# A change to a kernel

A Trainium2 kernel in raw Bass. Each change is traced through the code before it is run; then its result is given, and at the end why.

## The inputs

From the reference program:

~~~python
kernel_name = 'mk_gnn_preln_d2_gnn_r32_5d701c'
~~~

The reference program's inputs, by name, type and shape:

~~~text
x: float32 [3125, 160]
src: int32 [53125]
dst: int32 [53125]
edge_attr_16: float32 [53125, 16]
edge_attr_4: float32 [53125, 4]
node_vec1: float32 [3125, 1]
L0_gnn_gamma_s: float32 [64]
L0_gnn_beta_s: float32 [64]
L0_gnn_gamma_v: float32 [32]
L0_gnn_Ws_src: float32 [64, 64]
L0_gnn_Wv_src: float32 [32, 32]
L0_gnn_Ws_dst: float32 [64, 64]
L0_gnn_Wv_dst: float32 [32, 32]
L0_gnn_W_rbf: float32 [16, 224]
L0_gnn_W_alpha: float32 [96, 64]
L0_gnn_alpha_dot: float32 [1, 4, 16]
L0_gnn_Ws_val: float32 [96, 64]
L0_gnn_Wv_val: float32 [128, 32]
L0_gnn_Wg: float32 [64, 32]
L0_gnn_w2_ss: float32 [64]
L0_gnn_w2_sv: float32 [64]
L0_gnn_w2_vs: float32 [32]
L0_gnn_w2_vv0: float32 [32]
L0_gnn_w2_vv1: float32 [32]
L0_gnn_Ws_vlin: float32 [96, 64]
L0_gnn_Wv_vlin: float32 [128, 32]
L0_gnn_Wps: float32 [64, 64]
L0_gnn_Wpv: float32 [32, 32]
L1_gnn_wm000: float32 [64, 1, 64]
L1_gnn_wm011: float32 [64, 1, 32]
L1_gnn_wm101: float32 [32, 1, 32]
L1_gnn_wm110: float32 [32, 1, 64]
L1_gnn_lm0: float32 [64, 64]
L1_gnn_lm1: float32 [32, 32]
L1_gnn_wu000: float32 [64, 64, 64]
L1_gnn_wu011: float32 [64, 32, 32]
L1_gnn_wu101: float32 [32, 64, 32]
L1_gnn_wu110: float32 [32, 32, 64]
L1_gnn_lu0: float32 [64, 64]
L1_gnn_lu1: float32 [32, 32]
~~~

## The kernel

This version passes the check below. Parts that the changes do not touch are left out, as marked.

~~~python
from contextlib import ExitStack
import concourse.bass as bass
from concourse import mybir
F32 = mybir.dt.float32
BF16 = mybir.dt.bfloat16
I32 = mybir.dt.int32
ALU = mybir.AluOpType
ACT = mybir.ActivationFunctionType
AX = mybir.AxisListType
N, E = 3125, 53125
CS, CV = 64, 32
D = CS + 3 * CV
H = 4
# ... lines 14 to 17 left out
T = 4
# ... lines 19 to 23 left out
LOW = -1.0e30
EPS = 1e-5
S2, S3 = 2.0 ** -0.5, 3.0 ** -0.5
R96 = 96.0 ** -0.5
K0, K1 = (CS * CS + CV * CV) ** -0.5, (2 * CS * CV) ** -0.5
Q = 128
EP = 53248
GE = EP // (T * Q)
WE = T * Q
TB = 8 * T
NBATCH = GE // 8
LAG = 9
PAY = 26
Y_AT, R_AT, DST_AT, POS_AT, RANK_AT = 2, 6, 23, 24, 25
HI, LO = 49, 64
# ... lines 39 to 45 stand in the diff
RUNS = ((V2, 3 * CV), (V1, 2 * CV + CS), (SC, 2 * CV + CS), (V0, 2 * CV + CS))
U_AT = (0, 96, 224, 352)
UW = 480
SUMS = [(2 * p + t, c) for p in range(T // 2) for c in range(4) for t in range(2)]
SUM_NO = {s: n for n, s in enumerate(SUMS)}
# ... lines 51 to 53 left out
        self.sem, self.per = sem, per
# ... lines 55 to 68 left out
    def back(self, n):
        return Group(self.i, self.off - n, self.stride, self.end)
# ... lines 71 to 76 left out
def wait(eng, event, g, k=None):
    if not g.exists():
        return
    if isinstance(event, Ring):
        eng.wait_ge(event.of(g), event.value(g))
    else:
        eng.wait_ge(event.sem, event.value(g, k))
class Count:
    def __init__(self, sem, step=1):
        self.sem, self.step, self.n = sem, step, 0
    def __call__(self, ins):
        self.n += self.step
        ins.then_inc(self.sem, self.step)
        return self.n
    def wait(self, eng, n=None):
        eng.wait_ge(self.sem, self.n if n is None else n)
def build(nc, x, src, dst, edge4, edges, dst_at, w, out):
    ctx = ExitStack()
    with ctx:
        def sb(name, shape, dt=F32):
# ... lines 97 to 99 left out
        def event(name, per=1):
            return Event(sem(name), per)
# ... lines 102 to 105 left out
        def dram(name, shape, dt=F32):
# ... lines 107 to 114 left out
        ps = ctx.enter_context(nc.psum_tensor("ps", [128, 8, 512], F32))
        xs = sb("xs", [P, NT, D])
        hs = sb("hs", [P, NT, D])
        ident = sb("ident", [128, 128])
        before = sb("before", [128, 128])
        first_row = sb("first_row", [128, 128])
        places = sb("places", [128, 128])
        after = sb("after", [HI, HI])
# ... lines 123 to 128 left out
        def part(width, dt=F32):
            a = cut["at"]
            cut["at"] = a + width
            assert cut["at"] <= 42000, cut["at"]
            v = room[:, a:a + width]
            return v if dt == F32 else v.bitcast(dt)
# ... lines 135 to 147 left out
        cut["at"] = 0
        e_pay = [part(T * PAY).rearrange("p (t c) -> p t c", t=T) for _ in range(4)]
        g_src = [part(T * D) for _ in range(2)]
# ... lines 151 to 158 stand in the diff
        sg = part(WE)
        tg = part(WE)[0:96]
        gv = part(WE)[0:96]
        ht = [part(T * HW).rearrange("p (t c) -> p t c", t=T) for _ in range(8)]
        logit_all = part(H * TB)
        logit = logit_all.rearrange("p (h t) -> p h t", h=H)
        rank_all = part(H * TB)
        ranks_of = rank_all.rearrange("p (h t) -> p h t", h=H)
        rank = rank_all[:, 0:TB]
# ... lines 168 to 173 left out
        b_logit, b_rank = part(128), part(128)
        b_gap = part(129)
        b_fore, b_back = part(128), part(128)
        b_row = part(512)[0:1]
# ... lines 178 to 182 left out
        b_into = part(2 * H * TB)[0:1].rearrange("p (k c) -> p k c", k=2)
        b_rest = part(2 * H)[0:1].rearrange("p (k h) -> p k h", k=2)
        b_was = part(1)[0:1]
        b_carry = part(2 + H)
        b_max = part(128)
        b_rank0 = part(TB)
        b_prev0 = part(1)
        place = part(TB)
        hop = part(TB)
        rank0_i = part(TB, I32)
# ... lines 193 to 199 stand in the diff
        wG = part(96)
        wLr = part(H)
        wUg, wUs = part(UW), part(CS + CV)
# ... lines 203 to 245 left out
        def norm(dve, dv, raw, res, c, root, relu, stat, tmp, var_ready, std_ready):
# ... lines 247 to 257 left out
            nc.vector.tensor_scalar(stat[:, 3, :], stat[:, 2, :], 1.0 / c, EPS, ALU.mult, ALU.add).then_inc(var_ready, 1)
# ... lines 259 to 286 left out
        def turn(pe, j, tile, taken, turned, kept):
# ... lines 288 to 290 left out
            nc.tensor.transpose(ps[:, b, 0:P], tile[b][:, 0:128], ident[0:P, 0:P]).then_inc(turned.sem, 1)
            nc.tensor.transpose(ps[0:32, b, 128:128 + P], tile[b][:, 128:D], ident[0:P, 0:P]).then_inc(turned.sem, 1)
# ... lines 293 to 304 left out
        with nc.Block() as block:
            @block.sync
            def _(sp):
# ... lines 308 to 313 left out
                ld = lambda a, b: weights_loaded(sp.dma_start(a, b, allow_slow_non_contiguous=True))
                for k, (ws, wv) in enumerate(((w["Ws_src"], w["Wv_src"]), (w["Ws_dst"], w["Wv_dst"]))):
                    ld(wA[V0:V0 + 32, k * D + V0:k * D + V0 + 32], wv)
                    ld(wA[V1:V1 + 32, k * D + V1:k * D + V1 + 32], wv)
                    ld(wA[SC:SC + 64, k * D + SC:k * D + SC + 64], ws)
                    ld(wB[0:32, k * D + V2:k * D + V2 + 32], wv)
                Wr = w["W_rbf"]
                r_ss, r_sv = Wr[:, 0:64], Wr[:, 64:128]
# ... lines 322 to 345 stand in the diff
                    for r in (0, CS):
                        ld(wLr[r + h * CS // H:r + (h + 1) * CS // H, h:h + 1], a)
                Wh, Wl = w["Wv_vlin"], w["Ws_vlin"]
                for k, to in ((2, 0), (0, 1), (1, 2)):
                    ld(wUg[32 * k:32 * k + 32, to * CV:(to + 1) * CV], Wh[64:96, :])
                for j, (s_at, plus, minus) in enumerate(((32, 0, 96), (0, 64, 96), (64, 0, 32))):
                    a, b, at = (j + 1) % 3, (j + 2) % 3, U_AT[1 + j]
                    ld(wUg[32 * j:32 * j + 32, at + s_at:at + s_at + CS], Wl[64:96, :])
                    ld(wUg[32 * b:32 * b + 32, at + plus:at + plus + CV], Wh[96:128, :])
# ... lines 355 to 363 left out
                sp.dma_start(sums.rearrange("(p j) c -> p j c", p=P), zero_row.unsqueeze(1).broadcast_to([P, SLOTS // P, SW])).then_inc(tables_stored, 16)
# ... lines 365 to 372 left out
            def _(pool):
# ... lines 374 to 377 left out
                nc.gpsimd.memset(ident[:, :], 0.0).then_inc(pool_step, 1)
                nc.gpsimd.memset(before[:, :], 1.0).then_inc(pool_step, 1)
                nc.gpsimd.memset(first_row[:, :], 1.0).then_inc(pool_step, 1)
# ... lines 381 to 399 left out
            def _(dve):
# ... lines 401 to 436 left out
                nc.vector.scalar_tensor_tensor(n_rank, n_base[:, LO:2 * LO], -float(NOWHERE), n_there,
                                               ALU.add, ALU.mult).then_inc(base_made, 1)
# ... lines 439 to 455 left out
                nc.vector.tensor_scalar(stat[:, 3, :], stat[:, 2, :], 1.0 / CV, EPS, ALU.mult, ALU.add).then_inc(var_ready, 1)
# ... lines 457 to 459 left out
                dv(nc.vector.tensor_tensor(tmp[:, :, 0:3 * CV], vec,
                                           stat[:, 5, :].unsqueeze(2).broadcast_to([P, NT, 3 * CV]), ALU.mult))
                dv.wait(dve)
                for o, i in to_rows(nn, tmp[:, :, 0:3 * CV]):
                    nc.vector.tensor_tensor(o, i, row(2 * CS, 2 * CS + CV), ALU.mult).then_inc(nn_ready, 1)
                dve.wait_ge(weights_loaded.sem, weights_loaded.n)
                sc = []
                mul = lambda ap, f, g=None: sc.append(
# ... lines 468 to 477 stand in the diff
                mul(wUs[64:128, CS:CS + CV], w2col[64:128, 4:5], 0.5)
                mul(wUg[0:96, 0:96], w2col[0:96, 0:1], 0.5)
                for j, (s_at, plus, minus) in enumerate(((32, 0, 96), (0, 64, 96), (64, 0, 32))):
                    a, b, at = (j + 1) % 3, (j + 2) % 3, U_AT[1 + j]
                    for r, c, n, k, f in ((j, s_at, CS, 1, 0.5 * S3), (b, plus, CV, 2, 0.5 * S2), (a, minus, CV, 2, -0.5 * S2)):
                        mul(wUg[32 * r:32 * r + 32, at + c:at + c + n], w2col[32 * r:32 * r + 32, k:k + 1], f)
                for ins in sc:
                    ins.then_inc(weights_scaled, 1)
# ... lines 486 to 501 left out
            def _(pe):
                pe.wait_ge(consts_made, 8)
                def tally(c):
# ... lines 505 to 508 left out
                    for t in range(16):
                        begin = isinstance(c.i, int) and c.off == 0 and t == 0
                        ins = nc.tensor.matmul(ps[0:HI, 4, 0:LO], oh[:, t, :], ol[:, t, :], start=begin, stop=True,
                                               skip_group_check=True)
                    ins.then_inc(many_added.sem, 1)
# ... lines 514 to 518 left out
                def body(j, new, old):
# ... lines 520 to 522 left out
                    if old:
# ... lines 524 to 527 left out
                        for a in (V2, D + V2):
                            ins = nc.tensor.matmul(o[:, a:a + CV], nB[g.b][0:32, 0:P], wB[0:32, a:a + CV],
                                                   start=False, stop=True, skip_group_check=True)
                        ins.then_inc(projected.sem, 1)
# ... lines 532 to 542 left out
        def sort_sem(name):
            sort_sems.append(sort_ctx.enter_context(nc.semaphore(name)))
# ... lines 545 to 557 left out
        with nc.Block() as block:
# ... lines 559 to 579 left out
            def _(dve):
# ... lines 581 to 588 left out
                def earlier(j):
# ... lines 590 to 593 left out
                    for t in range(T):
                        nc.vector.scalar_tensor_tensor(s_early[b][:, t, :], ps[:, b, t * Q:(t + 1) * Q],
                                                       s_pay[q][:, t, DST_AT:DST_AT + 1], before[:, :],
                                                       ALU.is_equal, ALU.mult).then_inc(early_seen.sem, 1)
                def find(j):
# ... lines 599 to 601 left out
                    nc.vector.tensor_tensor(s_pick[b], ps[:, 5 + b, :].rearrange("p (t k c) -> p t k c", t=T, k=2),
                                            s_lo[b].unsqueeze(2).broadcast_to([Q, T, 2, LO]), ALU.mult).then_inc(picked.sem, 1)
# ... lines 604 to 640 left out
            def _(pe):
                tr = nc.tensor.transpose
                mm = nc.tensor.matmul
                tally = ps[0:HI, 4, 0:LO]
                mm(tally, ident[0:HI, 0:HI], n_base[:, 0:LO], start=True, stop=True).then_inc(counts_set, 1)
                pe.wait_ge(counts_set, 9)
                def body(j):
# ... lines 648 to 650 left out
                    for t in range(T):
                        ins = tr(ps[:, b, t * Q:(t + 1) * Q], s_pay[q][:, t, DST_AT:DST_AT + 1].broadcast_to([Q, Q]), ident[:, :])
                    ins.then_inc(dst_turned.sem, 1)
# ... lines 654 to 656 left out
                    for t in range(T):
                        ins = tr(ps[0:HI, 2 + b, t * Q:(t + 1) * Q], s_hi[b][:, t, :], ident[:, :])
                    ins.then_inc(hi_turned.sem, 1)
# ... lines 660 to 673 left out
                    sp.sem_clear(v)
        sort_ctx.close()
        places_cleared = sem("places_cleared")
# ... lines 677 to 685 stand in the diff
        gv_made = event("gv_made")
        lg_made, lg_kept = event("lg_made"), event("lg_kept", 2)
        us_made, u_made, zeroed = event("us_made"), event("u_made", T), event("zeroed")
        t0_made, comb, folded = event("t0_made", 4 * T), event("comb", 4 * T), event("folded")
        vx_made, local_made = event("vx_made", 5), event("local_made")
        sm_made, rows_kept = event("sm_made", T), event("rows_kept", T)
        rows_stored = sem("rows_stored")
        spread, spread_kept = event("spread"), event("spread_kept", 3)
        scanned = event("scanned", 3)
        ends_turned, ends_kept = event("ends_turned"), event("ends_kept")
        row_step = event("row_step", 16)
        rest_exp = event("rest_exp")
        carried, carry_kept = event("carried"), event("carry_kept")
# ... lines 699 to 724 left out
        with nc.Block() as block:
            @block.sync
            def _(sp):
# ... lines 728 to 734 left out
                def store(k):
# ... lines 736 to 740 left out
                    for t in range(T):
                        wait(sp, rows_kept, k, t)
# ... lines 743 to 746 left out
                        sp.dma_start(sums[bass.ds(at[t], Q), :], rows[(T * u + t) % 8]).then_inc(rows_stored, 16)
# ... lines 748 to 758 left out
            def _(pool):
# ... lines 760 to 764 left out
                nc.gpsimd.memset(b_end, LOW).then_inc(places_cleared, 1)
                nc.gpsimd.memset(b_start, LOW).then_inc(places_cleared, 1)
                nc.gpsimd.memset(b_was, LOW).then_inc(places_cleared, 1)
                nc.gpsimd.memset(b_prev0, 0.0).then_inc(places_cleared, 1)
                pool.wait_ge(places_cleared, 9)
                def gather(g):
                    b, q = g.b, g.off % 4
                    wait(pool, edges_loaded, g)
                    wait(pool, feat_added, g.back(2))
# ... lines 774 to 787 left out
            def _(dve):
                def radial(g):
# ... lines 790 to 792 left out
                    nc.vector.tensor_tensor(outer[b].rearrange("p t (c r) -> p t c r", c=4),
                                            e_pay[q][:, :, R_AT:R_AT + NB].unsqueeze(2).broadcast_to([Q, T, 4, NB]),
                                            e_pay[q][:, :, Y_AT:Y_AT + 4].unsqueeze(3).broadcast_to([Q, T, 4, NB]),
                                            ALU.mult).then_inc(outer_built.sem, 1)
                def features(j):
                    b = j.b
                    wait(dve, nodes_gathered, j)
                    wait(dve, f_turned, j.back(1))
                    nc.vector.tensor_tensor(feat[:, :, 0:D], g_src[b].rearrange("p (t c) -> p t c", t=T),
                                            g_dst[b].rearrange("p (t c) -> p t c", t=T),
                                            ALU.add).then_inc(feat_added.sem, 1)
                def combine(g, t, c):
# ... lines 805 to 812 left out
                    h = ht[g.off % 8]
                    nc.vector.scalar_tensor_tensor(
                        h[:, t, at:at + n], ps[:, U_BANK[t], U_AT[c]:U_AT[c] + n],
                        e_pay[g.off % 4][:, t, Y_AT + c:Y_AT + c + 1], h[:, t, at:at + n],
# ... lines 817 to 825 stand in the diff
                    wait(dve, sm_made, k.back(2))
                    e = ex[:, :, T * u:T * u + T].rearrange("p h t -> p t h")
                    for a, n in HEADS:
                        nc.vector.tensor_tensor(
                            vx[b][:, :, a:a + H * n].rearrange("p t (h a) -> p t h a", h=H),
                            ht[u][:, :, a:a + H * n].rearrange("p t (h a) -> p t h a", h=H),
                            e.unsqueeze(3).broadcast_to([Q, T, H, n]), ALU.mult).then_inc(vx_made.sem, 1)
# ... lines 833 to 837 left out
                def scan_tiles(s):
                    wait(dve, spread_kept, s)
                    wait(dve, fin_step, s.back(1))
                    nc.vector.tensor_tensor(b_gap[:, 1:Q], b_rank[:, 0:Q - 1], b_rank[:, 1:Q], ALU.subtract).then_inc(scanned.sem, 1)
                    wait(dve, scanned, s, 0)
                    nc.vector.tensor_tensor_scan(b_fore, b_gap[:, 0:Q], b_logit, LOW, ALU.add, ALU.max).then_inc(scanned.sem, 1)
                    nc.vector.tensor_tensor_scan(b_back[:, ::-1], b_gap[:, Q:0:-1], b_logit[:, ::-1], LOW, ALU.add, ALU.max
                                                 ).then_inc(scanned.sem, 1)
                def scan_batch(s):
                    fore, back, lead, tail = (b_row[:, 128 * k:128 * k + 128] for k in range(4))
                    heads = lambda v: v.rearrange("p (h t) -> p h t", h=H)
                    step = lambda ins: ins.then_inc(row_step.sem, 1)
                    wait(dve, ends_kept, s)
                    wait(dve, carried, s.back(1))
# ... lines 852 to 872 left out
                def rest(s):
# ... lines 874 to 876 left out
                    nc.vector.tensor_tensor(b_rest[:, 0], into, b_start[:, :, 0], ALU.max).then_inc(rest_step.sem, 1)
                    wait(dve, rest_step, s, 0)
                    nc.vector.tensor_tensor(b_rest[:, 0], into, b_rest[:, 0], ALU.subtract).then_inc(rest_step.sem, 1)
                def maxima(s):
                    wait(dve, carry_kept, s)
                    wait(dve, ends_turned, s)
                    nc.vector.tensor_tensor_scan(b_fore, b_gap[:, 0:Q], b_logit, b_carry[:, 0:1], ALU.add, ALU.max).then_inc(fin_step.sem, 1)
# ... lines 884 to 889 left out
                    nc.vector.tensor_tensor(b_max, b_logit, b_max, ALU.subtract).then_inc(fin_step.sem, 1)
                    nc.vector.tensor_copy(b_end[:, :, 0], b_end[:, :, TB]).then_inc(fin_step.sem, 1)
                def places_in(s, k):
                    wait(dve, spread_kept, s)
                    wait(dve, local_made, k)
                    nc.vector.tensor_tensor(place, rank, b_rank0, ALU.subtract).then_inc(place_made.sem, 1)
                def next_rows(s, k):
                    step = lambda ins: ins.then_inc(late_step.sem, 1)
# ... lines 898 to 904 left out
                    wait(dve, rows_kept, k)
                    wait(dve, carry_kept, s)
# ... lines 907 to 913 left out
                def body(j):
                    new, old = halves(j)
# ... lines 916 to 923 left out
                    if old:
                        wait(dve, vx_made, g.back(8))
                        nc.vector.memset(ht[g.off % 8][:, :, V0:V0 + 2 * CV], 0.0).then_inc(zeroed.sem, 1)
# ... lines 927 to 938 stand in the diff
                        for t, c in SUMS[8:16]:
                            combine(g, t, c)
                        wait(dve, comb, g)
                        v = ht[g.off % 8][:, :, V0:V0 + 2 * CV]
# ... lines 943 to 949 left out
                    if new:
                        wait(dve, tg_made, j)
                        wait(dve, v_made, j)
                        wait(dve, u_made, j.back(1))
                        nc.vector.scalar_tensor_tensor(gv[:, :], tg[:, :], 1.0, ps[0:96, 5, :],
                                                       ALU.add, ALU.mult).then_inc(gv_made.sem, 1)
# ... lines 956 to 962 left out
            def _(act):
                def keep(out_, in_, ev, scale=1.0):
                    nc.scalar.activation(out_, in_, ACT.Copy, scale=scale).then_inc(ev.sem, 1)
# ... lines 966 to 973 stand in the diff
                    u = k.off % 8
                    wait(act, sm_made, k, t)
                    if k.back(2).exists():
# ... lines 977 to 979 left out
                    keep(rows[(T * u + t) % 8], ps[:, 7, 0:SW], rows_kept)
                act.wait_ge(places_cleared, 9)
                def body(j):
                    new, old = halves(j)
                    g, k, s = j.back(1), j.back(LAG), batch_of(j)
# ... lines 985 to 1009 stand in the diff
                    keep_row(k, 1)
# ... lines 1011 to 1017 stand in the diff
                        wait(act, g_made, j.back(1))
                        wait(act, sg_made, j.back(1))
                        keep(xv[64:128, :], ps[64:128, 2, :], xv_kept)
                    keep_row(k, 2)
                    if new:
                        keep(rl[0:64, :], ps[0:64, 2, :], xv_kept)
# ... lines 1024 to 1026 left out
                        nc.scalar.activation(sg[64:128, :], xv[64:128, :], ACT.Tanh, scale=0.5).then_inc(sg_made.sem, 1)
                    if s:
                        wait(act, rest_step, s)
# ... lines 1030 to 1036 stand in the diff
                        nc.scalar.activation(tg[:, :], ps[0:96, 6, :], ACT.Tanh, scale=0.5).then_inc(tg_made.sem, 1)
                        wait(act, lg_made, j)
                        if s:
                            wait(act, place_made, s)
                        u = j.off % 8
                        keep(logit[:, :, T * u:T * u + T], ps[:, 2, 0:T * H].rearrange("p (t h) -> p h t", t=T), lg_kept)
                        keep(ranks_of[:, :, T * u:T * u + T],
                             e_pay[j.off % 4][:, :, RANK_AT].unsqueeze(1).broadcast_to([Q, H, T]), lg_kept)
# ... lines 1045 to 1047 left out
                    if s:
# ... lines 1049 to 1052 left out
                        keep(ex_all, ps[:, 7, 0:128], ex_kept)
# ... lines 1054 to 1058 left out
            def _(pe):
                tr = nc.tensor.transpose
                mm = nc.tensor.matmul
# ... lines 1062 to 1072 stand in the diff
                    for t in range(T):
                        ins = mm(ps[:, 2, t * 96:(t + 1) * 96], sg[:, t * Q:(t + 1) * Q], wUs, start=True, stop=True)
                    ins.then_inc(us_made.sem, 1)
                def vectors_terms(g, t):
                    if t == 0:
                        wait(pe, gv_made, g)
                        wait(pe, comb, g.back(1))
# ... lines 1080 to 1086 stand in the diff
                    if t == 0:
                        wait(pe, vx_made, k)
                        wait(pe, local_made, k)
                        wait(pe, late_step, batch_in(k))
# ... lines 1091 to 1096 stand in the diff
                def body(j):
                    new, old = halves(j)
                    g, k, s = j.back(1), j.back(LAG), batch_of(j)
                    if new:
# ... lines 1101 to 1157 stand in the diff
                        mm(ps[:, 2, :], wX0, prod[0], start=True, stop=False)
                        mm(ps[:, 2, :], wX4, prod[4], start=False, stop=True).then_inc(x_made.sem, 1)
                        mm(ps[0:96, 5, :], wV4, prod[4], start=True, stop=True)
                        for p in range(3):
                            ins = mm(ps[32 * p:32 * p + 32, 5, :], wV[p], prod[1 + p], start=False, stop=True,
# ... lines 1163 to 1185 stand in the diff
                        tr(ps[:, 7, 0:128], b_max, ident[:, :]).then_inc(ex_turned.sem, 1)
                pe.wait_ge(places_cleared, 9)
                edge_steps(pe, body)
# ... lines 1189 to 1192 left out
        top = part(NT * H)[0:P].rearrange("p (j h) -> p j h", j=NT)
# ... lines 1194 to 1215 left out
        with nc.Block() as block:
            @block.sync
            def _(sp):
                sp.dma_start(rank_at, ranks[0:N].rearrange("(p j) -> p j", p=P)).then_inc(ranks_loaded, 16)
                sp.wait_ge(cleared3, 2)
                ld = lambda a, b: weights3_loaded(sp.dma_start(a, b, allow_slow_non_contiguous=True))
# ... lines 1222 to 1262 left out
            def _(dve):
# ... lines 1264 to 1297 left out
                nc.vector.tensor_scalar(wMA[0:64, P_ONE:P_ONE + D], wMA[0:64, P_ONE:P_ONE + D], 32.0 ** -0.5, None, ALU.mult).then_inc(scaled3, 1)
                nc.vector.tensor_scalar(wMA[64:128, P_ONE:P_ONE + D], wMA[64:128, P_ONE:P_ONE + D], 0.125, None, ALU.mult).then_inc(scaled3, 1)
                nc.vector.tensor_scalar(wMB[0:32, P_ONE:P_ONE + D], wMB[0:32, P_ONE:P_ONE + D], 32.0 ** -0.5, None, ALU.mult).then_inc(scaled3, 1)
                for t, n in ((wMA, 128), (wMB, 32)):
                    for a, b, f in ((P_DIST, P_DIR, R96), (P_DIR, P_VEC, R96 * S3), (P_VEC, PW, R96)):
                        nc.vector.tensor_scalar(t[0:n, a:b], t[0:n, a:b], f, None, ALU.mult).then_inc(scaled3, 1)
# ... lines 1304 to 1379 left out
        with nc.Block() as block:
# ... lines 1381 to 1440 left out
            def _(dve):
# ... lines 1442 to 1447 left out
                def masks(j):
# ... lines 1449 to 1453 left out
                    nc.vector.tensor_tensor(m_same[b], ps[0:P, b, 0:W].rearrange("p (t e) -> p t e", t=T),
                                            m_src_f[b].unsqueeze(2).broadcast_to([P, T, P]), ALU.is_equal).then_inc(m_masked.sem, 1)
                    wait(dve, m_firsts_made, j.back(1))
                    nc.vector.tensor_scalar(m_away, m_src_f[b], -1.0, pcol[:, 0:1], ALU.mult, ALU.add).then_inc(m_firsts_made.sem, 1)
                    wait(dve, m_masked, j)
                    wait(dve, m_counted, j.back(1))
                    nc.vector.tensor_tensor(m_early, m_same[b], before[0:P, 0:P].unsqueeze(1).broadcast_to([P, T, P]),
                                            ALU.mult).then_inc(m_early_made.sem, 1)
# ... lines 1462 to 1466 left out
                    nc.vector.tensor_tensor(m_moved, m_away, m_cnt, ALU.mult).then_inc(m_firsts_made.sem, 1)
# ... lines 1468 to 1471 left out
                def messages(g):
# ... lines 1473 to 1476 left out
                    for t in range(T):
                        nc.vector.scalar_tensor_tensor(o[:, t, :], r[:, t, P_DIST:P_DIST + D], y[:, 4 * t + 3:4 * t + 4],
                                                       r[:, t, P_ONE:P_ONE + D], ALU.mult, ALU.add).then_inc(m_combined.sem, 1)
                    wait(dve, m_combined, g.back(1))
                    nc.vector.tensor_tensor(m_vec, r[:, :, P_VEC:PW].unsqueeze(2).broadcast_to([P, T, 3, CV]),
                                            y.rearrange("p (t c) -> p t c", c=4)[:, :, 0:3].unsqueeze(3).broadcast_to([P, T, 3, CV]),
                                            ALU.mult).then_inc(m_combined.sem, 1)
# ... lines 1484 to 1492 left out
                def body(j):
                    new, old = halves(j)
# ... lines 1495 to 1503 left out
            def _(pe):
                def body(j):
                    new, old = halves(j)
                    if new:
                        wait(pe, m_copied, j)
                        wait(pe, m_masked, j.back(2))
                        for t in range(T):
                            ins = nc.tensor.transpose(ps[0:P, j.b, t * P:(t + 1) * P],
                                                      m_src_f[j.b][:, t:t + 1].broadcast_to([P, P]), ident[0:P, 0:P])
                        ins.then_inc(m_turned.sem, 1)
                    if old:
# ... lines 1515 to 1518 left out
                        for t in range(T):
                            if t % 2 == 0:
                                wait(pe, m_kept, g.back(2), t // 2)
                            ins = nc.tensor.matmul(ps[0:P, 2 + 2 * b + t // 2, (t % 2) * D:(t % 2 + 1) * D],
                                                   m_same[b][:, t, :], m_edge[b][:, t, :], start=True, stop=True)
                            if t % 2:
                                ins.then_inc(m_summed.sem, 1)
                steps(pe, body)
            @block.scalar
            def _(act):
                def body(j):
                    new, old = halves(j)
# ... lines 1531 to 1552 left out
        both = part(CS)
# ... lines 1554 to 1584 left out
        with nc.Block() as block:
            @block.sync
            def _(sp):
# ... lines 1588 to 1590 left out
                ld = lambda a, b: weights5_loaded(sp.dma_start(a, b, allow_slow_non_contiguous=True))
# ... lines 1592 to 1604 left out
            def _(pool):
                nc.gpsimd.memset(room[:, w5_at:w5_end], 0.0).then_inc(cleared5, 1)
                pool.wait_ge(cats_made, 7)
                def body(j):
                    for k in (1, 2):
# ... lines 1610 to 1612 left out
                        nc.gpsimd.tensor_tensor(q_part[k - 1].rearrange("p (u v) -> p u v", u=CV), l, r,
                                                ALU.mult).then_inc(q_rest.sem, 1)
# ... lines 1615 to 1693 left out
            def _(act):
# ... lines 1695 to 1704 left out
                def keep(out_, in_, ev):
                    nc.scalar.activation(out_, in_, ACT.Copy).then_inc(ev.sem, 1)
# ... lines 1707 to 1731 left out
            def _(pe):
# ... lines 1733 to 1735 left out
                def turn_quad(j, k):
# ... lines 1737 to 1744 left out
                    for c in range(4):
                        at = 128 * (4 * k + c)
                        ins = nc.tensor.transpose(ps[:, 4 + k % 2, c * P:(c + 1) * P], q[:, at:at + 128], ident[0:P, 0:P])
                    ins.then_inc(q_turned.sem, 1)
                def add_quad(j, k):
# ... lines 1750 to 1752 left out
                    for c in range(4):
                        n, r = 4 * k + c, CS * (c % 2)
                        ins = nc.tensor.matmul(ps[r:r + CS, 6, 0:P], wQ[:, n * CS:(n + 1) * CS], qT[k % 3][:, c * P:(c + 1) * P],
                                               start=(n < 2), stop=True, skip_group_check=True)
                    ins.then_inc(q_used.sem, 1)
                def body(j):
# ... lines 1759 to 1764 left out
                    for k in range(YW // 512):
                        ins = nc.tensor.matmul(ps[0:P, k, :], catT, wY[:, 512 * k:512 * (k + 1)], start=True, stop=True)
# ... lines 1767 to 1799 left out
    at = np.full(EP, N, np.int32)
# ... lines 1801 to 1813 left out
~~~

## The check

Each version is built for the chip and then run in the instruction-level simulator with its race detector on. The run must end, and the outputs must be finite and agree with the reference within bounds. A version can fail by a data race, a semaphore race, a deadlock, NaN or inf, wrong values, a read of memory that it has not written, or a refusal by the build. The simulator fills memory that was never written with NaN and refuses most reads of bytes that still belong to an earlier tile.

## Change 1, to the kernel above

~~~diff
--- before.py
+++ after.py
@@ -39,7 +39,7 @@
 SLOTS = 27 * P
 NOWHERE = SLOTS - 1
 SW = D + H
-O_BANK, F_BANK, L_BANK = 0, (1, 0, 1, 0), (5, 1, 0, 5, 0)
+O_BANK, F_BANK, L_AT = 0, (1, 0), ((5, 0), (5, 1), (0, 0), (0, 1), (5, 0))
 V0, V1, SC, V2 = 0, 32, 64, 128
 HEADS = ((V0, CV // H), (V1, CV // H), (SC, CS // H), (V2, CV // H))
 HW = D + 2 * CV
@@ -151,8 +151,8 @@
         g_dst = [part(T * D) for _ in range(2)]
         outer = [part(T * 64).rearrange("p (t c) -> p t c", t=T) for _ in range(2)]
         feat = part(T * 256).rearrange("p (t c) -> p t c", t=T)
-        oT = part(WE)[0:64]
-        fT = [part(WE) for _ in range(4)]
+        oT = part(WE // 2)
+        fT = [part(WE) for _ in range(2)]
         prod = [part(WE) for _ in range(5)]
         xv = part(WE)
         rl = part(WE)
@@ -193,7 +193,7 @@
         edge_end = cut["at"]
         cut["at"] = w_at = max(node_end, edge_end)
         wl_all = part(5 * 128)
-        wL = [wl_all[0:64, k * 128:(k + 1) * 128] for k in range(5)]
+        wL = [wl_all[:, k * 128:(k + 1) * 128] for k in range(5)]
         wX0, wX4 = part(128), part(128)
         wV = [part(32) for _ in range(3)]
         wV4 = part(96)
@@ -322,24 +322,26 @@
                 r_vs, r_vv0, r_vv1 = Wr[:, 128:160], Wr[:, 160:192], Wr[:, 192:224]
                 lw = [[(0, 1, r_vv0), (32, 2, r_vv0), (64, 0, r_ss)],
                       [(0, 0, r_vs), (32, 3, r_vv1), (64, 1, r_sv)],
-                      [(0, 0, r_vs), (32, 2, r_sv), (96, 1, r_vv1)],
-                      [(0, 3, r_sv), (64, 0, r_vs), (96, 2, r_vv1)],
-                      [(0, 2, r_vv1), (32, 3, r_vv1), (64, 1, r_vv1), (96, 3, r_vv0)]]
+                      [(0, 3, r_vv1), (32, 0, r_vs), (64, 2, r_sv)],
+                      [(0, 2, r_vv1), (32, 1, r_vv1), (64, 3, r_sv)],
+                      [(0, 3, r_vv0), (32, 2, r_vv1), (64, 1, r_vv1), (96, 0, r_vs)]]
                 for k in range(5):
                     for col, c, b in lw[k]:
-                        ld(wL[k][16 * c:16 * c + 16, col:col + b.shape[1]], b)
+                        for r in (0, 64):
+                            ld(wL[k][r + 16 * c:r + 16 * c + 16, col:col + b.shape[1]], b)
                 for col, m in ((0, w["W_alpha"]), (64, w["Ws_val"])):
                     ld(wX0[0:32, col:col + 64], m[64:96, :])
                     ld(wX0[32:64, col:col + 64], m[64:96, :])
                     ld(wX0[64:128, col:col + 64], m[0:64, :])
-                    ld(wX4[96:128, col:col + 64], m[64:96, :])
+                    ld(wX4[0:32, col:col + 64], m[64:96, :])
                 Wv = w["Wv_val"]
-                for k, (s_at, vs_at, c_at) in enumerate(((64, 0, 32), (32, 0, 96), (0, 64, 96))):
-                    ld(wV[k][s_at:s_at + 64, :], Wv[0:64, :])
-                    ld(wV[k][vs_at:vs_at + 32, :], Wv[64:96, :])
-                    ld(wV[k][c_at:c_at + 32, :], Wv[96:128, :])
+                for k, (v0, v1) in enumerate(((64, 96), (96, 64), (96, 96))):
+                    ld(wV[k][64:128, :], Wv[0:64, :])
+                    ld(wV[k][0:32, :], Wv[v0:v0 + 32, :])
+                    ld(wV[k][32:64, :], Wv[v1:v1 + 32, :])
+                for k, at in enumerate((96, 96, 64)):
+                    ld(wV4[32 * k + 32:32 * k + 64, 32 * k:32 * k + 32], Wv[at:at + 32, :])
                 for k in range(3):
-                    ld(wV4[32 * k:32 * k + 32, 32 * k:32 * k + 32], Wv[96:128, :])
                     ld(wG[64:128, 32 * k:32 * k + 32], w["Wg"])
                 for h in range(H):
                     a = w["alpha_dot"][0, h, :].rearrange("(a o) -> a o", o=1)
@@ -468,10 +470,11 @@
                     nc.vector.tensor_scalar(ap, ap, f, g, ALU.mult, ALU.mult) if g is not None
                     else nc.vector.tensor_scalar(ap, ap, f, None, ALU.mult))
                 mul(wX0[0:64, :], S3)
-                mul(wX4[96:128, :], S3)
-                for k, c_at in enumerate((32, 96, 96)):
-                    mul(wV[k][c_at:c_at + 32, :], S2)
-                mul(wV4[0:96, :], -S2)
+                mul(wX4[0:32, :], S3)
+                for k, at, f in ((0, 32, S2), (1, 0, -S2), (2, 0, S2), (2, 32, -S2)):
+                    mul(wV[k][at:at + 32, :], f)
+                mul(wV4[32:64, :], -S2)
+                mul(wV4[64:96, :], S2)
                 mul(wLr[0:64, :], 0.2)
                 mul(wLr[64:128, :], 0.8)
                 mul(wUs[64:128, 0:CS], w2col[64:128, 3:4], 0.5)
@@ -677,9 +680,9 @@
         edges_loaded = ring("edges_loaded", 4, 16)
         nodes_gathered = pair("nodes_gathered", 2 * T * 16)
         outer_built = event("outer_built")
-        feat_added, feat_dup = event("feat_added"), event("feat_dup", 2)
+        feat_added, feat_dup = event("feat_added"), event("feat_dup")
         outer_turned, outer_kept = event("outer_turned"), event("outer_kept")
-        f_turned, f_kept = event("f_turned", 4), event("f_kept", 4)
+        f_turned, f_kept = event("f_turned", 2), event("f_kept", 2)
         l_made, prod_made = event("l_made", 5), event("prod_made", 5)
         x_made, v_made, xv_kept = event("x_made"), event("v_made"), event("xv_kept", 3)
         g_made, tg_made, sg_made = event("g_made"), event("tg_made"), event("sg_made", 2)
@@ -817,9 +820,13 @@
                         ALU.mult, ALU.add).then_inc(comb.sem, 1)
                 def product(j, k):
                     wait(dve, l_made, j, k)
-                    f = (0, 0, 1, 2, 3)[k]
+                    f = k // 4
                     wait(dve, f_kept, j, f)
-                    nc.vector.tensor_tensor(prod[k], ps[:, L_BANK[k], :], fT[f], ALU.mult).then_inc(prod_made.sem, 1)
+                    at, half = L_AT[k]
+                    by_tile = lambda v: v.rearrange("p (i b e) -> p b i e", i=2, b=2)
+                    nc.vector.tensor_tensor(by_tile(prod[k]),
+                                            ps[:, at:at + 2, 256 * half:256 * half + 256].rearrange("p b (i e) -> p b i e", i=2),
+                                            by_tile(fT[f]), ALU.mult).then_inc(prod_made.sem, 1)
                 def weigh(k):
                     b, u = k.b, k.off % 8
                     wait(dve, ex_kept, batch_in(k))
@@ -927,12 +934,13 @@
                     if new:
                         wait(dve, x_made, j.back(1))
                         wait(dve, v_made, j.back(1))
-                        for p in range(3):
-                            product(j, p)
+                        product(j, 0)
+                        product(j, 1)
                     if old:
                         for t, c in SUMS[0:8]:
                             combine(g, t, c)
                     if new:
+                        product(j, 2)
                         product(j, 3)
                         product(j, 4)
                     if old:
@@ -966,8 +974,8 @@
                 def double(j):
                     wait(act, feat_added, j)
                     wait(act, f_turned, j.back(1))
-                    keep(feat[:, :, D:D + 64], feat[:, :, V0:V0 + 64], feat_dup)
-                    keep(feat[:, :, D + 64:D + 96], feat[:, :, V2:V2 + 32], feat_dup)
+                    keep(feat[:, :, D:D + 96].rearrange("p t (k c) -> p t k c", k=3),
+                         feat[:, :, V2:V2 + 32].unsqueeze(2).broadcast_to([Q, T, 3, CV]), feat_dup)
                 def keep_row(k, t):
                     if not k.exists():
                         return
@@ -985,25 +993,28 @@
                     if new:
                         wait(act, outer_turned, j)
                         wait(act, l_made, j.back(1))
-                        keep(oT, ps[0:64, O_BANK, :], outer_kept)
+                        keep(oT, ps[:, O_BANK, 0:WE // 2], outer_kept)
                     if s:
                         wait(act, spread, s)
                         wait(act, fin_step, s.back(1))
                         wait(act, late_step, s.back(1))
-                        keep(b_logit, ps[:, 6, 0:128], spread_kept)
-                        keep(b_rank, ps[:, 6, 128:256], spread_kept, -LOW)
-                        keep(b_rank0, ps[:, 6, 256:256 + TB], spread_kept)
-                    if new:
-                        for p in range(4):
-                            wait(act, f_turned, j, p)
-                            wait(act, prod_made, j.back(1))
-                            keep(fT[p], ps[:, F_BANK[p], :], f_kept)
+                        keep(b_logit, ps[:, 7, 0:128], spread_kept)
+                        keep(b_rank, ps[:, 7, 128:256], spread_kept, -LOW)
+                        keep(b_rank0, ps[:, 7, 256:256 + TB], spread_kept)
+                    if new:
+                        wait(act, f_turned, j, 0)
+                        wait(act, prod_made, j.back(1))
+                        keep(fT[0], ps[:, F_BANK[0], :], f_kept)
                     keep_row(k, 0)
                     if old:
                         wait(act, vx_made, g.back(8))
                         wait(act, us_made, g)
                         h = ht[g.off % 8]
-                        for t in range(T):
+                    for t in range(T):
+                        if t == 2 and new:
+                            wait(act, f_turned, j, 1)
+                            keep(fT[1], ps[:, F_BANK[1], :], f_kept)
+                        if old:
                             for c, to, at, n in ((0, SC, 0, CS), (1, D, CS, CV), (2, D + CV, CS, CV), (3, V2, CS, CV)):
                                 nc.scalar.activation(h[:, t, to:to + n], ps[:, 2, t * 96 + at:t * 96 + at + n], ACT.Copy,
                                                      scale=e_pay[g.off % 4][:, t, Y_AT + c:Y_AT + c + 1]).then_inc(t0_made.sem, 1)
@@ -1011,7 +1022,7 @@
                     if s:
                         wait(act, ends_turned, s)
                         wait(act, row_step, s.back(1))
-                        keep(b_row, ps[0:1, 6, :], ends_kept)
+                        keep(b_row, ps[0:1, 7, :], ends_kept)
                     if new:
                         wait(act, x_made, j)
                         wait(act, lg_made, j.back(1))
@@ -1030,7 +1041,7 @@
                         wait(act, carried, s.back(1))
                         nc.scalar.activation(b_rest[:, 1], b_rest[:, 0], ACT.Exp).then_inc(rest_exp.sem, 1)
                         wait(act, carried, s)
-                        keep(b_carry, ps[:, 6, 0:2 + H], carry_kept)
+                        keep(b_carry, ps[:, 7, 0:2 + H], carry_kept)
                     if new:
                         wait(act, g_made, j)
                         wait(act, gv_made, j.back(1))
@@ -1062,11 +1073,16 @@
                 def weights_of(j, k):
                     if k == 0:
                         wait(pe, gv_made, j.back(1))
-                    elif k < 3:
-                        wait(pe, f_kept, j, 1 + k)
-                    else:
-                        wait(pe, prod_made, j, (0, 2)[k - 3])
-                    mm(ps[:, L_BANK[k], :], wL[k], oT, start=True, stop=True).then_inc(l_made.sem, 1)
+                        wait(pe, tg_made, j.back(1))
+                    elif k == 2:
+                        wait(pe, f_kept, j, 1)
+                    elif k == 4:
+                        wait(pe, prod_made, j, 1)
+                    at, half = L_AT[k]
+                    for b in range(2):
+                        ins = mm(ps[:, at + b, 256 * half:256 * half + 256], wL[k][64 * b:64 * b + 64, :], oT[64 * b:64 * b + 64, :],
+                                 start=True, stop=True)
+                    ins.then_inc(l_made.sem, 1)
                 def scalars_terms(g):
                     wait(pe, sg_made, g)
                     wait(pe, lg_kept, g, 0)
@@ -1080,7 +1096,7 @@
                     if t >= 2:
                         wait(pe, comb, g, SUM_NO[t - 2, 3])
                     mm(ps[:, U_BANK[t], 0:UW], gv[:, t * Q:(t + 1) * Q], wUg[0:96, :], start=True, stop=True).then_inc(u_made.sem, 1)
-                def sum_rows(k, t):
+                def sum_rows(k, t, s):
                     if not k.exists():
                         return
                     n = T * (k.off % 8) + t
@@ -1091,6 +1107,10 @@
                         wait(pe, rows_kept, k.back(1))
                     else:
                         wait(pe, rows_kept, k, t - 1)
+                    if s and t < 3:
+                        wait(pe, (spread_kept, spread_kept, ends_kept)[t], s)
+                    elif s:
+                        wait(pe, carry_kept, s)
                     mm(ps[:, 7, 0:SW], local[k.b][:, t, :], vx[k.b][:, t, :], start=True, stop=True)
                     mm(ps[0:1, 7, 0:SW], hop[:, n:n + 1], rows[(n - 1) % 8] if n else row_kept, start=False, stop=True,
                        skip_group_check=True).then_inc(sm_made.sem, 1)
@@ -1101,57 +1121,50 @@
                         wait(pe, outer_built, j)
                         wait(pe, prod_made, j.back(1))
                         settle(pe, 2)
-                        for t in range(T):
-                            ins = tr(ps[0:64, O_BANK, t * Q:(t + 1) * Q], outer[j.b][:, t, :], ident[:, :])
+                        for t in range(0, T, 2):
+                            ins = tr(ps[:, O_BANK, t * 64:t * 64 + 128], outer[j.b][:, t:t + 2, :].rearrange("p t c -> p (t c)"),
+                                     ident[:, :])
                         ins.then_inc(outer_turned.sem, 1)
                     if s:
-                        wait(pe, tg_made, g)
+                        wait(pe, rows_kept, k.back(1))
                         wait(pe, lg_kept, g)
-                        tr(ps[:, 6, 0:128], logit_all, ident[:, :])
-                        tr(ps[:, 6, 128:256], rank_all, ident[:, :])
-                        mm(ps[:, 6, 256:256 + TB], first_row[:, :], rank, start=True, stop=True).then_inc(spread.sem, 1)
+                        tr(ps[:, 7, 0:128], logit_all, ident[:, :])
+                        tr(ps[:, 7, 128:256], rank_all, ident[:, :])
+                        mm(ps[:, 7, 256:256 + TB], first_row[:, :], rank, start=True, stop=True).then_inc(spread.sem, 1)
                     if new:
                         wait(pe, feat_added, j)
-                        for p, a in enumerate((0, 32, 64, 128)):
-                            if p == 2:
-                                sum_rows(k, 0)
-                                if old:
-                                    scalars_terms(g)
-                            if p == 1:
-                                wait(pe, outer_kept, j)
-                            elif p > 1:
-                                wait(pe, f_kept, j, p - 2)
-                            if p == 2:
-                                wait(pe, feat_dup, j)
-                            for t in range(T):
-                                ins = tr(ps[:, F_BANK[p], t * Q:(t + 1) * Q], feat[:, t, a:a + 128], ident[:, :])
-                            ins.then_inc(f_turned.sem, 1)
-                    else:
-                        sum_rows(k, 0)
-                        if old:
-                            scalars_terms(g)
+                        for t in range(T):
+                            ins = tr(ps[:, F_BANK[0], t * Q:(t + 1) * Q], feat[:, t, 0:128], ident[:, :])
+                        ins.then_inc(f_turned.sem, 1)
+                    sum_rows(k, 0, s)
+                    if old:
+                        scalars_terms(g)
                     if new:
                         wait(pe, outer_kept, j)
                         weights_of(j, 0)
                         weights_of(j, 1)
-                        weights_of(j, 2)
+                        wait(pe, feat_dup, j)
+                        for t in range(T):
+                            ins = tr(ps[:, F_BANK[1], t * Q:(t + 1) * Q], feat[:, t, 128:256], ident[:, :])
+                        ins.then_inc(f_turned.sem, 1)
                     if old:
                         vectors_terms(g, 0)
                         vectors_terms(g, 1)
                     if new:
+                        weights_of(j, 2)
                         weights_of(j, 3)
                         weights_of(j, 4)
-                    sum_rows(k, 1)
+                    sum_rows(k, 1, s)
                     if s:
-                        wait(pe, spread_kept, s)
+                        wait(pe, rows_kept, k, 1)
                         wait(pe, scanned, s)
                         for p, col in enumerate((b_fore[:, Q - 1:Q], b_back[:, 0:1], b_rank[:, 0:1], b_rank[:, Q - 1:Q])):
-                            ins = tr(ps[0:1, 6, 128 * p:128 * p + 128], col, ident[:, :])
+                            ins = tr(ps[0:1, 7, 128 * p:128 * p + 128], col, ident[:, :])
                         ins.then_inc(ends_turned.sem, 1)
                     if old:
                         vectors_terms(g, 2)
                         vectors_terms(g, 3)
-                    sum_rows(k, 2)
+                    sum_rows(k, 2, s)
                     if new:
                         wait(pe, t0_made, g)
                         wait(pe, prod_made, j)
@@ -1163,23 +1176,21 @@
                                      skip_group_check=True)
                         ins.then_inc(v_made.sem, 1)
                     if s:
-                        wait(pe, ends_kept, s)
+                        wait(pe, rows_kept, k, 2)
                         wait(pe, rest_exp, s)
                         wait(pe, row_step, s)
                         for p in range(2):
-                            mm(ps[:, 6, p:p + 1], b_into[:, p], first_row[0:1, 0:1], start=True, stop=True)
-                        mm(ps[:, 6, 2:2 + H], first_row[0:1, :], b_rest[:, 1], start=True, stop=True).then_inc(carried.sem, 1)
+                            mm(ps[:, 7, p:p + 1], b_into[:, p], first_row[0:1, 0:1], start=True, stop=True)
+                        mm(ps[:, 7, 2:2 + H], first_row[0:1, :], b_rest[:, 1], start=True, stop=True).then_inc(carried.sem, 1)
                     if new:
                         wait(pe, xv_kept, j, 0)
-                        wait(pe, tg_made, g)
-                        if s:
-                            wait(pe, carry_kept, s)
+                        wait(pe, prod_made, j)
                         mm(ps[0:96, 6, :], wG[64:128, :], xv[64:128, :], start=True, stop=True).then_inc(g_made.sem, 1)
                         wait(pe, xv_kept, j)
                         for t in range(T):
                             ins = mm(ps[:, 2, t * H:(t + 1) * H], rl[:, t * Q:(t + 1) * Q], wLr, start=True, stop=True)
                         ins.then_inc(lg_made.sem, 1)
-                    sum_rows(k, 3)
+                    sum_rows(k, 3, s)
                     if s:
                         wait(pe, ex_ready, s)
                         wait(pe, rows_kept, k)
~~~

### Trace

1. The hunks in order.
 - Constants: `F_BANK` becomes (1, 0); `L_BANK` becomes `L_AT`, pairs (first bank, half).
 - Buffers: `oT` [128, 256], two `fT`, `wL[k]` on all 128 partitions.
 - Weight loads: new `lw` rows 2 to 4, each block loaded at r = 0 and 64; new `wX4`, `wV`, `wV4` layouts.
 - Scaling: `mul` calls follow the new layout.
 - Events: `feat_dup` 1, `f_turned` 2, `f_kept` 2 per trip.
 - DVE: `product` reads two banks; trip order 0,1 | combine | 2,3,4.
 - ACT: `double` writes three copies of V2; `b_*` reads move from bank 6 to bank 7; `fT[1]` is kept inside the t loop.
 - PE: `weights_of` makes two 64-row matmuls per k; `sum_rows` gains `s`; spread, ends and carry move to bank 7.

2. Feature layout. `feat[:, :, 0:128]` is V0, V1, SC (64 wide). Columns 128:160 are V2, D = 160, so the second chunk 128:256 is V2 four times. The copy writes 160:256 from 128:160, source [Q,T,3,CV] by broadcast, destination 96 columns as k=3, c=32. Shapes agree and the ranges are disjoint.

3. Algebra. fT[0] rows: v0, v1, s. fT[1] rows: v2 ×4.
 - prod[0], k=0: rows 0 v0·Y1·vv0, rows 32 v1·Y2·vv0, rows 64 s·Y0·ss. wX0 is unchanged.
 - prod[1]: v0·Y0·vs, v1·Y3·vv1, s·Y1·sv.
 - prod[2]: v0·Y3·vv1, v1·Y0·vs, s·Y2·sv.
 - prod[3]: v0·Y2·vv1, v1·Y1·vv1, s·Y3·sv.
 - prod[4]: v2·(Y3·vv0, Y2·vv1, Y1·vv1, Y0·vs).

 Scalars need v·Y vv0: prod[0] and prod[4] rows 0:32, and wX4[0:32] has m[64:96] scaled S3. Correct.
 Output 0: Wv sv rows 64:128, vs at 0:32 (64), and vv1 cross v1Y3 at 32:64 scaled S2, minus v2Y2 through wV4[32:64, 0:32] at -S2. Cross x = v1Y3 − v2Y2: correct.
 Output 1: vs at 32:64 (v1), `(96, 64)` gives rows 0:32 Wv[96], v0Y3, scaled -S2. wV4[64:96, 32:64] is v2Y1 at +S2. Cross y = v2Y1 − v0Y3: correct.
 Output 2: v0Y2 +S2, v1Y1 −S2: correct; vs is v2Y0 in rows 96:128, wV4[96:128, 64:96] from Wv[64:96], unscaled. Correct. The old signs agree: output 0 c_at 32 was v1·Y3 at S2, the wV4 terms all −S2.

4. Does wV4 reach enough partitions, and are its unset places zero? `part(96)` is 128 rows; the previous version used `wV4` with `prod[4]` over 128 rows and set only 0:96, so zeros had to come from a memset on a line left out. The `wL` halves: row 64+16c+15 is at most 127. `wl_all` was sliced at 0:64 but allocated on 128 rows; which rows the left-out memset covers is not printed. wX4 likewise relied on unset zeros in 0:96. Each of these weights is covered by the same `w_at` region, since `cut["at"] = w_at` precedes `wl_all`; the later block uses `room[:, w5_at:w5_end]` whole. No printed line contradicts it.

5. Scaling count. Old `mul` in the changed part: wX0, wX4, three wV, wV4, six. New: wX0, wX4, four wV, and two wV4, eight. The waiter on `weights_scaled` is not printed; `sc` is a list and its length can be used. Is a hard count present? In the printed text none is. The start partition 32 with 32 rows and 64 with 32 rows are in one quadrant each. The weight loads likewise count through `weights_loaded.n`, whose final value is read by `dve.wait_ge(weights_loaded.sem, weights_loaded.n)`.

6. Outer transpose. Two tiles, input [128, 128], give ps[:, 0, t*64 : +128] at t=0, 2: columns 0:128, 128:256. Partition 64b+c holds tile t+b; column 128i+e. `oT` is 256 wide, matching `WE // 2`. The matmul with b takes rows 64b of wL and oT, output [128, 256] in bank at+b. So bank at+b, column (i, e) is tile 2i+b. `by_tile` splits 512 as i, b, e and reorders to p b i e: tile 2i+b. The PSUM slice is p b (i e). All operands are [128,2,2,128]: four dims, and equal. One PSUM input: legal.

7. Do the two row tiles clash? b=0 uses row group 0-63, b=1 rows 64-127. They write different banks (at, at+1), so concurrent running does not put two row tiles in one bank. But k=0 and k=1 share banks 5 and 6: order is k0b0→5, k0b1→6, k1b0→5, k1b1→6; each bank sees one row tile only. For k=2: bank 0, then 1. k=4: banks 5, 6 half 0. Closed: per bank the row tile is constant here. Half 256 starts with `start=True`, which clears bits of the bank but nothing accumulates there.

8. Bank hand-over. Bank 0: outer transpose; ACT keeps oT; F_BANK[1]=0 transposes after `outer_kept`; then k=2 writes bank 0 after `wait(pe, f_kept, j, 1)`, and bank 1 after f_kept 0 which the same count implies. Index 1 of two means 2(j)+2. Does vectors_terms touch bank 0 or 1? `U_BANK` lies in left-out lines; it was compatible with L banks 5,1,0,5,0 and F banks 1,0, so U is neither 5... the passing order put vectors_terms 0,1 between weights 2 and 3; U banks 3 and 4 are the likely ones. Unprinted. Next trip's outer transposes wait `prod_made` of j-1. F_BANK[0]=1 follows that too.

9. Banks 5 and 6. k=0 waits `gv_made` j-1 (reads 5) and `tg_made` j-1 (reads 6). k=4 writes 5,6 half 0 after `prod_made, j, 1`: PE writes both banks when product 0 and 1 are done. v matmuls write bank 5 after `wait(pe, prod_made, j)`. `wG` writes bank 6 after `prod_made`. Within k=0/k=1, does DVE read bank 5 half 0 for product 0 while PE writes half 1 for k=1? `product(j, 0)` waits only `l_made, j, k` with k=0, so value 5j+1; the k=0 increment rides the second matmul. PE then issues k=1 with no wait: `weights_of` for k==1 has none of the branches. DVE product 0 reads bank 5 and 6, columns 0:256, while k=1 writes banks 5 and 6, columns 256:512, all quadrants.

10. Does anything delay product 0? It also waits `f_kept, j, 0`. That may already be met: ACT keeps fT[0] after f_turned 0, while PE does sum_rows, scalars_terms and then weights. On the first trip f_kept may come later than k=1, but in steady state with no ordering edge. Old banks were 5, 1, 0: disjoint for consecutive k, and k=3 waited `prod_made, j, 0`. The same gap stands between k=2 and k=3, banks 0 and 1. The Trainium skill's PSUM page states that TensorE-write and VectorE-read on one bank × quadrant collide even at disjoint columns.

11. Would it be reported? Bytes are disjoint, so a byte-overlap detector would not see it; the check's race class names bank conflicts. k=1's matmul starts directly after k=0's, streams about 256 columns per half, while DVE needs a semaphore hop to start. The read is unordered with that write whatever the timing. `product(j, 2)` waits `l_made` 5j+3, and k=3 follows unheld on PE: the same shape, second site.

12. Other edges. Bank 7: spread waits `rows_kept, k.back(1)`; sum_rows(k, 0, s) waits `spread_kept`; ends wait `rows_kept, k, 1`, and sum_rows 2 waits `ends_kept`; carry waits `rows_kept, k, 2`; sum 3 waits `carry_kept`. When k does not exist, `sum_rows` returns early, and the ends transpose waits only `scanned`, which descends from `spread_kept`; carry waits `rest_exp` and `row_step`, after `ends_kept`. The final `ex_turned` then follows `carry_kept` through `ex_ready`. Deadlock: ACT keep_row(0) precedes fT[1] and PE issues sum_rows 0 before; ACT's t=2 needs f_turned 1, PE's needs outer_kept and feat_dup, where `double` is on an ACT line not printed. No cycle shows.

13. Weighing. Algebra, layouts and hand-overs close. What stays open is PE writing one half of banks 5/6 (and 0/1) while DVE may read the other half, with no wait between. It recurs each trip and nothing printed orders it, so a bank conflict is the forecast.

Verdict before the run: it fails with a data race (chance of passing: 36 in 100).

### Result

The version failed with a data race.

~~~text
PsumBankConflict: PSUM bank conflict (core 0): DVE READ(ps) and the earlier PE WRITE(ps) both use PSUM bank 5, partitions 0-31, and nothing orders them: the earlier instruction is PE instruction #2216 and engine DVE is only synchronized with PE instructions through #2215.
Prior Instruction I-11741 :  PE Matmult out=[dt.float32@ps_set+2816:[[4096, 128], [1, 256]]] in=[dt.float32@room_set+4512:[[42000, 64], [1, 256]], dt.float32@room_set+24734:[[42000, 64], [1, 128]]] start_tensor_calc=True stop_tensor_calc=True tile_size=(64, 128) tile_position=(0, 0) 
Current Instruction I-6197 : DVE TensorTensor wait:S[f_kept]>=1 out=[dt.float32@room_set+5792:[[42000, 128], [128, 2], [256, 2], [1, 128]]] in=[dt.float32@ps_set+2560:[[4096, 128], [512, 2], [1, 256]], dt.float32@room_set+4768:[[42000, 128], [128, 2], [256, 2], [1, 128]]] op=AluOpType.mult  update:S[prod_made]++1
~~~

## Trying a fix

Steps 9 to 11 found it. PE #2216 is weights 1, b=0: offset 2816 = 5*512+256, bank 5's second half. The DVE instruction is `product(j, 0)`, reading from 2560; its `l_made` wait reaches only #2215. Products 0 and 2 must await l_made indices 1 and 3.

~~~diff
--- before.py
+++ after.py
@@ -820,5 +820,5 @@
                         ALU.mult, ALU.add).then_inc(comb.sem, 1)
                 def product(j, k):
-                    wait(dve, l_made, j, k)
+                    wait(dve, l_made, j, (1, 1, 3, 3, 4)[k])
                     f = k // 4
                     wait(dve, f_kept, j, f)
~~~

Products 0 and 1 now follow both weight pairs in banks 5 and 6; products 2 and 3 follow both in banks 0 and 1. Weights 1 and 3 wait for no product, and weights 4 waits only for product 1, so no cycle arises. The run stopped at its first product, so bank 7 order and the new weight layout remain untested; they are the main risk. Chance of passing: 85 in 100.

The patched version passed the check.

The run confirms the added order and shows no second fault; bank 7 and the new weights passed only together with the rest, and no chip ran it. The patch cures the fault. It gives up product 0's overlap with weights 1, and product 2's with weights 3. That second site, banks 0 and 1, is mended by the same line, though no run tested it alone.

## Why change 1 failed

The deciding rule is in the Trainium skill's PSUM page: a TensorE write and a VectorE read of one bank and quadrant collide even at disjoint columns. Before the change, `L_BANK` = (5, 1, 0, 5, 0) kept consecutive k in different banks, and k=3 waited for product 0. A chip would be harmed whenever the two accesses overlap in time, with error 1004 and mostly wrong reads.

The trace in hindsight. The forecast was right. Steps 9 and 10 decided it, and both hold. One clause of step 11 is not borne out by the text: it says that the check's race class names bank conflicts, but the printed check names no bank conflict, and it is the message that shows one counted as a data race. The pair has no ordering edge on any trip, the first included, where the run stopped. Step 11's start-up timing is a guess, and so are step 8's "banks 3 and 4" for `U_BANK`. Steps 4 and 12 rest on left-out lines for the zeroed weight rows and for the call of `double`. The passing run of the patched version shows no fault from those doubts, without showing the left-out lines. The second site that step 11 names, products against the weights of k=3 in banks 0 and 1, appeared in no message.

To carry over. When matmul outputs are repacked so that two results share a PSUM bank and quadrant, check that the read of one result and the write of the other are ordered, whichever comes first, since the conflict goes by bank and quadrant and not by columns.
